# A change to a kernel

A Trainium2 kernel in raw Bass. Each change is traced through the code before it is run; then its result is given, and at the end why.

## The inputs

From the reference program:

~~~python
kernel_name = 'mk_hybrid_d1_jaxref_r4_6a0e86'
~~~

The reference program's inputs, by name, type and shape:

~~~text
L0_attn_a_x: float32 [4, 1024, 256]
L0_attn_a_w_qkv: float32 [768, 256]
L0_attn_a_w_gated: float32 [256, 256]
L0_attn_a_w_proj: float32 [256, 256]
L0_attn_a_gn_weight: float32 [256]
L0_attn_a_gn_bias: float32 [256]
L0_attn_b_time_maa_x: float32 [256]
L0_attn_b_time_maa_wkvrg: float32 [5, 256]
L0_attn_b_tm_w1: float32 [256, 160]
L0_attn_b_tm_w2: float32 [5, 32, 256]
L0_attn_b_time_decay: float32 [256]
L0_attn_b_td_w1: float32 [256, 64]
L0_attn_b_td_w2: float32 [64, 256]
L0_attn_b_time_faaaa: float32 [16, 16]
L0_attn_b_Wr: float32 [256, 256]
L0_attn_b_Wk: float32 [256, 256]
L0_attn_b_Wv: float32 [256, 256]
L0_attn_b_Wg: float32 [256, 256]
L0_attn_b_Wo: float32 [256, 256]
L0_attn_b_ln_w: float32 [256]
L0_attn_b_ln_b: float32 [256]
L0_ffn_Wg: float32 [8, 256]
L0_ffn_bg: float32 [8]
L0_ffn_w1: float32 [8, 512, 256]
L0_ffn_w2: float32 [8, 256, 256]
~~~

## The kernel

This version passes the check below. Parts that the changes do not touch are left out, as marked.

~~~python
from contextlib import ExitStack
import concourse.bass as bass
from concourse import mybir
ALU = mybir.AluOpType
ACT = mybir.ActivationFunctionType
F32 = mybir.dt.float32
BF16 = mybir.dt.bfloat16
AX = mybir.AxisListType.X
P = 128
C = 256
KT = C // P
B, T = 4, 1024
TILES = B * T // P
TPB = T // P
NH, HD = 16, 16
HPT = P // HD
EPS = 1e-5
BANK = 512
SPLIT = 1024
def one_pass(ap):
    return ap.bitcast(mybir.dt.float32r)
def moments(dve, stats, scratch, mean, vare, step, first, n):
    even, odd = stats[:, :, 0:3], stats[:, :, 3:6]
    total, apart, squares = scratch[:, 0, :], scratch[:, 1, :], scratch[:, 2, :]
    dve.tensor_tensor(total, even[:, :, 1], odd[:, :, 1], ALU.add).then_inc(step, 1)
    dve.tensor_tensor(apart, even[:, :, 1], odd[:, :, 1], ALU.subtract).then_inc(step, 1)
    dve.tensor_tensor(squares, even[:, :, 2], odd[:, :, 2], ALU.add).then_inc(step, 1)
    dve.wait_ge(step, first + 1)
    dve.tensor_scalar(mean, total, 0.5, None, ALU.mult).then_inc(step, 1)
    dve.wait_ge(step, first + 2)
    dve.tensor_tensor(apart, apart, apart, ALU.mult).then_inc(step, 1)
    dve.wait_ge(step, first + 3)
    dve.tensor_scalar(squares, squares, 1.0 / n, EPS, ALU.mult, ALU.add).then_inc(step, 1)
# ... lines 34 to 40 stand in the diff
        def ps(name, shape):
            return ctx.enter_context(nc.psum_tensor("ret_" + name, shape, F32))
        def sem(name):
            return ctx.enter_context(nc.semaphore("ret_" + name))
        PAIR = 2 * HD
# ... lines 46 to 51 stand in the diff
        rope_sin = sb("rope_sin", [P, TPB, 2 * C])
        ident = sb("ident", [P, P])
        causal = sb("causal", [P, P])
        par_of = sb("par_of", [P, 2])
        same_in_pair = sb("same_in_pair", [P, PAIR])
        head_mean = sb("head_mean", [P, P])
        gn_w = sb("gn_w", [P, KT])
        gn_b = sb("gn_b", [P, KT])
        expo = sb("expo", [P, TPB])
        stats = sb("stats", [P, TPB, 6])
        scratch = sb("scratch", [P, 3, TPB])
        mean = sb("mean", [P, TPB])
        vare = sb("vare", [P, TPB])
# ... lines 65 to 70 stand in the diff
        v = sb("v", [P, 2, C])
        v_heads = sb("v_heads", [P, 2, NH, PAIR])
        qkt = sb("qkt", [P, 2, 4, P])
        q_par = sb("q_par", [P, 2, KT, 2, P])
        probs = sb("probs", [P, GROUPS, KT, 2, P])
        state = sb("state", [P, KT, PAIR])
        state_add = sb("state_add", [P, KT, PAIR])
        yt = sb("yt", [P, 2, KT, T])
        silu_g = sb("silu_g", [P, 2, KT, T])
        ynorm = sb("ynorm", [P, KT, T])
        gn_stats = sb("gn_stats", [P, KT, 2, 6])
        gn_sum = sb("gn_sum", [P, KT])
        gn_dev = sb("gn_dev", [P, KT, 4])
        gn_dev_sum = sb("gn_dev_sum", [P, KT])
        gn_squares = sb("gn_squares", [P, KT])
        gn_var = sb("gn_var", [P, KT])
        gn_mean = sb("gn_mean", [P, KT])
        gn_vare = sb("gn_vare", [P, KT])
# ... lines 89 to 97 stand in the diff
        ps_xt, ps_v, ps_g = ps_xvg[:, 0:C], ps_xvg[:, 0:C], ps_xvg[:, C:2 * C]
        ps_qkt = ps("ps_qkt", [P, BANK])
        ps_state = ps_qkt[:, 0:KT * PAIR]
        ps_yp = ps("ps_yp", [P, BANK])
        ps_y = ps_yp[:, 0:C]
        first_loaded = sem("first_loaded")
        first_stats = sem("first_stats")
        first_moments = sem("first_moments")
        first_rstd = sem("first_rstd")
        first_consts_loaded = sem("first_consts_loaded")
        early_consts_loaded = sem("early_consts_loaded")
        next_consts_loaded = sem("next_consts_loaded")
        consts_loaded = sem("consts_loaded")
        zeroed = sem("zeroed")
        ln_stats = sem("ln_stats")
        ln_moments = sem("ln_moments")
        ln_rstd = sem("ln_rstd")
# ... lines 115 to 120 stand in the diff
        rope_parts = sem("rope_parts")
        rope_done = sem("rope_done")
        qkt_in_psum = sem("qkt_in_psum")
        qkt_ready = sem("qkt_ready")
        q_par_ready = sem("q_par_ready")
        score_in_psum = sem("score_in_psum")
        probs_ready = sem("probs_ready")
        y_in_psum = sem("y_in_psum")
        yt_ready = sem("yt_ready")
        state_in_psum = sem("state_in_psum")
        state_masked = sem("state_masked")
        state_ready = sem("state_ready")
        gate_in_psum = sem("gate_in_psum")
        gate_ready = sem("gate_ready")
        gn_half_stats = sem("gn_half_stats")
        gn_step = sem("gn_step")
        gn_sums = sem("gn_sums")
        gn_root = sem("gn_root")
        ynorm_ready = sem("ynorm_ready")
        gated_ready = sem("gated_ready")
        out_in_psum = sem("out_in_psum")
        x_added = sem("x_added")
        x_stats_ready = sem("x_stats_ready")
        w_raw_loaded = [sem(f"w_raw_loaded{n}") for n in range(2)]
        w_high_ready = sem("w_high_ready")
        w_low_ready = sem("w_low_ready")
        w_split_stored = [sem(f"w_split_stored{n}") for n in range(2)]
        raw_pieces = [d["f_w1"][:, 2 * e:2 * e + 2, k, :] for k in range(KT) for e in range(NE // 2)] + \
                     [d["f_w2"][:, 4 * e:4 * e + 4, k, :] for k in range(KT) for e in range(NE // 4)]
        PIECES = len(raw_pieces)
        first_consts = [(ident[:], d["ident"]), (w_qk[:], d["a_w_qk"])]
        early_consts = [(w_v[:], d["a_w_v"]), (rope_cos[:, 0, :], d["rope_cos"][:, 0, :]),
                        (rope_sin[:, 0, :], d["rope_sin"][:, 0, :]), (w_gate[:], d["a_w_gate"]), (par_of[:], d["par_of"])]
        next_consts = [(causal[:], d["causal"]), (same_in_pair[:], d["same_in_pair"]),
# ... lines 155 to 160 stand in the diff
        def states_before(i):
            return i - i // TPB
        def sums_before(i):
            return states_before(i) - (i + TPB - 1) // TPB
        def step_of(i):
            return i // TPB, i % TPB
        def pairs_before(i):
            b, t = step_of(min(i, TILES))
            return 0 if b == 0 else (b - 1) * PAIRS + max(0, min(t, TPB) - 5)
        def gn_read_before(i):
            b, t = step_of(min(i, TILES))
            if b == 0 or (b == 1 and t <= 2):
                return 0
            if t <= 2:
                return (b - 2) * GN_STEPS + 9
            return (b - 1) * GN_STEPS + (3 if t == 3 else 9)
        with nc.Block() as block:
            @block.sync
            def _(sp):
                sp.dma_start(x[:, 0:1, :], d["x"][:, 0:1, :]).then_inc(first_loaded, 16)
                for tile, array in first_consts:
                    sp.dma_start(tile, array).then_inc(first_consts_loaded, 16)
                sp.dma_start(x[:, 1:TPB, :], d["x"][:, 1:TPB, :]).then_inc(x_loaded, 16)
                for tile, array in early_consts:
                    sp.dma_start(tile, array).then_inc(early_consts_loaded, 16)
# ... lines 186 to 189 left out
                for b in range(1, B):
                    sp.wait_ge(x_loaded, b * 16)
                    sp.dma_start(x[:, b * TPB:(b + 1) * TPB, :], d["x"][:, b * TPB:(b + 1) * TPB, :]) \
                        .then_inc(x_loaded, 16)
                def load_piece(n):
# ... lines 195 to 197 left out
                    sp.dma_start(w_raw[:, n % 2, :].rearrange("p (e c) -> p e c", e=columns), raw_pieces[n]) \
# ... lines 199 to 201 left out
                for n in range(PIECES):
                    sp.wait_ge(w_low_ready, n + 1)
                    columns = slice(n % 2 * SPLIT, (n % 2 + 1) * SPLIT)
                    sp.dma_start(w_split[n // 2, 0][:, columns], w_high[:, n % 2, :]).then_inc(w_split_stored[n % 2], 16)
                    sp.dma_start(w_split[n // 2, 1][:, columns], w_low[:, n % 2, :]).then_inc(w_split_stored[n % 2], 16)
# ... lines 207 to 210 left out
                sp.wait_ge(x_loaded, 16 * B)
                sp.wait_ge(first_loaded, 16)
                sp.wait_ge(first_consts_loaded, 16 * len(first_consts))
                sp.wait_ge(early_consts_loaded, 16 * len(early_consts))
# ... lines 215 to 217 left out
            def _(pool):
# ... lines 219 to 224 left out
                def ln_root(b):
                    own = slice(1 if b == 0 else 0, TPB)
                    pool.wait_ge(ln_moments, (b + 1) * MOMENT_STEPS)
                    pool.tensor_tensor(rstd[:, own], vare[:, own], expo[:, own], ALU.pow).then_inc(ln_rstd, 1)
                def sum_rotation(i):
                    pool.wait_ge(rope_parts, (i + 1) * 3)
                    if i >= 2:
                        pool.wait_ge(y_in_psum, i - 1)
                    pool.tensor_tensor(roped[:, i % 2, :], rope_t1[:], rope_t2[:], ALU.add).then_inc(rope_done, 1)
                def sum_state(i):
                    pool.wait_ge(state_masked, states_before(i + 1))
                    pool.wait_ge(y_in_psum, i + 1)
                    pool.tensor_tensor(state[:], state[:], state_add[:], ALU.add).then_inc(state_ready, 1)
                def gn_inverse_root(b):
                    pool.wait_ge(gn_step, b * GN_STEPS + 9)
                    pool.tensor_tensor(gn_rstd[:], gn_vare[:], expo[:, 0:KT], ALU.pow).then_inc(gn_root, 1)
                def split_low(n):
# ... lines 242 to 247 stand in the diff
                ln_root(0)
                for i in range(TILES):
                    b, t = step_of(i)
                    if t == TPB - 2 and b < B - 1:
                        ln_root(b + 1)
# ... lines 253 to 258 stand in the diff
                        split_low(i // 2 - 3)
                sum_state(TILES - 2)
# ... lines 261 to 268 stand in the diff
                    b, t = step_of(i)
                    act.wait_ge(y_in_psum, i + 1)
                    act.activation(yt[:, b % 2, :, t * P:(t + 1) * P], ps_y.rearrange("p (k t) -> p k t", k=KT),
                                   ACT.Copy).then_inc(yt_ready, 1)
                def v_out(i):
                    act.wait_ge(v_in_psum, i + 1)
                    act.activation(v[:, i % 2, :], ps_v, ACT.Copy).then_inc(v_ready, 1)
                    for k in range(KT):
                        pairs = v_heads[:, i % 2, k * HPT:(k + 1) * HPT, :]
                        own = bass.AP(pairs.tensor, pairs.offset, [pairs.ap[0], [4 * HD, HPT // 2], [3 * HD, 2], [1, HD]])
                        act.activation(own, ps_v[:, k * P:(k + 1) * P].rearrange("p (n two e) -> p n two e", two=2, e=HD),
                                       ACT.Copy).then_inc(v_ready, 1)
                def gate_out(i):
                    b, t = step_of(i)
                    act.wait_ge(gate_in_psum, i + 1)
                    act.activation(silu_g[:, b % 2, :, t * P:(t + 1) * P], ps_g.rearrange("p (k t) -> p k t", k=KT),
                                   ACT.Silu).then_inc(gate_ready, 1)
                def qk_out(i):
                    act.wait_ge(qkt_in_psum, i + 1)
                    act.activation(qkt[:, i % 2, :, :], ps_qkt[:].rearrange("p (j t) -> p j t", j=4),
                                   ACT.Copy).then_inc(qkt_ready, 1)
                def split_high(n):
                    act.wait_ge(w_raw_loaded[n % 2], (n // 2 + 1) * 16)
                    if n >= 2:
                        act.wait_ge(w_split_stored[n % 2], n // 2 * 32)
                    act.activation(one_pass(w_high[:, n % 2, :]), w_raw[:, n % 2, :], ACT.Copy).then_inc(w_high_ready, 1)
                def normed(b, n):
                    act.wait_ge(gn_step, (b + 1) * GN_STEPS)
                    if b > 0:
                        act.wait_ge(out_in_psum, b * PAIRS)
                    for k in range(KT):
                        act.activation(ynorm[:, k, n * HALF:(n + 1) * HALF], yt[:, b % 2, k, n * HALF:(n + 1) * HALF],
                                       ACT.Identity, bias=gn_shift[:, k:k + 1], scale=gn_scale[:, k:k + 1]) \
                            .then_inc(ynorm_ready, 1)
                act.preload_act_table_set("silu_and_others")
                act.wait_ge(zeroed, 2)
# ... lines 305 to 310 stand in the diff
                    if b > 0 and t == 4:
                        normed(b - 1, 0)
                    gate_out(i)
                    qk_out(i)
                    if b > 0 and t == 4:
                        normed(b - 1, 1)
                    if 5 <= i < 5 + 2 * PIECES and i % 2 == 1:
                        split_high((i - 5) // 2)
                y_out(TILES - 2)
                y_out(TILES - 1)
                normed(B - 1, 0)
                normed(B - 1, 1)
            @block.tensor
            def _(pe):
                def transpose_x(i):
                    pe.wait_ge(xn_ready, i + 1)
                    if i >= 1:
                        pe.wait_ge(gate_ready, i)
                    for k in range(KT):
# ... lines 330 to 345 stand in the diff
                    for m in range(KT):
                        for k in range(KT):
                            mm = pe.matmul(ps_g[:, m * P:(m + 1) * P], w_gate[:, k, m * P:(m + 1) * P], xnt[:, i % 2, k, :],
                                           start=(k == 0), stop=(k == KT - 1))
                    mm.then_inc(gate_in_psum, 1)
                def transpose_qk(i):
                    pe.wait_ge(rope_done, i + 1)
                    if i >= 1:
                        pe.wait_ge(q_par_ready, i)
                        pe.wait_ge(state_masked, states_before(max(0, i - 1)))
                    for j in range(4):
                        mm = pe.transpose(ps_qkt[:, j * P:(j + 1) * P], roped[:, i % 2, j * P:(j + 1) * P], ident[:])
                    mm.then_inc(qkt_in_psum, 1)
                def scores(i):
                    pe.wait_ge(qkt_ready, i + 1)
                    pe.wait_ge(q_par_ready, i + 1)
                    if i >= 1:
                        pe.wait_ge(probs_ready, i)
# ... lines 364 to 420 left out
                pe.wait_ge(first_consts_loaded, 16 * len(first_consts))
# ... lines 422 to 458 left out
            def _(dve):
                def ln_statistics(b, tiles):
                    dve.wait_ge(x_loaded, (b + 1) * 16)
# ... lines 462 to 465 left out
                def ln_of_first():
                    dve.wait_ge(first_loaded, 16)
                    dve.bn_stats(stats[:, 0, :], x[:, 0, :]).then_inc(first_stats, 1)
                    dve.wait_ge(first_stats, 1)
                    moments(dve, stats[:, 0:1, :], scratch[:, :, 0:1], mean[:, 0:1], vare[:, 0:1], first_moments, 0, C)
                def ln_moments_of(b):
                    own = slice(1 if b == 0 else 0, TPB)
                    dve.wait_ge(ln_stats, (b + 1) * TPB - 1)
                    moments(dve, stats[:, own, :], scratch[:, :, own], mean[:, own], vare[:, own], ln_moments,
                            b * MOMENT_STEPS, C)
                def norm(i):
                    b, t = step_of(i)
                    if i == 0:
                        dve.wait_ge(first_rstd, 1)
                    elif i == 1 or t == 0:
                        dve.wait_ge(ln_rstd, b + 1)
                    if i >= 2:
# ... lines 483 to 488 stand in the diff
                    if i >= 1:
                        dve.wait_ge(rope_done, i)
                    pairs = ps_qk[:].rearrange("p (j two) -> p j two", two=2)
                    sin = rope_sin[:, t, :].rearrange("p (j two) -> p j two", two=2)
                    t2 = rope_t2[:].rearrange("p (j two) -> p j two", two=2)
                    dve.tensor_tensor(rope_t1[:], ps_qk[:], rope_cos[:, t, :], ALU.mult).then_inc(rope_parts, 1)
                    for e in range(2):
                        dve.tensor_tensor(t2[:, :, e], pairs[:, :, 1 - e], sin[:, :, e], ALU.mult) \
                            .then_inc(rope_parts, 1)
                def mask(i):
                    if i >= 1:
                        dve.wait_ge(y_in_psum, i)
                    dve.wait_ge(score_in_psum, i + 1)
                    dve.tensor_tensor(probs[:].rearrange("p g k h t -> p (g k h) t"),
                                      score[:].rearrange("p g (h t) -> p (g h) t", t=P),
                                      causal[:].unsqueeze(1).to_broadcast([P, NH, P]), ALU.mult).then_inc(probs_ready, 1)
                def spread_q(i):
# ... lines 506 to 536 left out
                def gn_variance(b):
# ... lines 538 to 540 left out
                    dve.tensor_tensor(gn_dev[:], parts[:, :, :, 1], gn_mean[:].unsqueeze(2).to_broadcast([P, KT, 4]),
                                      ALU.subtract).then_inc(gn_step, 1)
# ... lines 543 to 553 left out
                def gn_factors(b):
# ... lines 555 to 561 left out
                    dve.tensor_tensor(gn_shift[:], gn_b[:], gn_shift[:], ALU.subtract).then_inc(gn_step, 1)
# ... lines 563 to 573 left out
                def stats_of_out(b, pair):
                    dve.wait_ge(x_added, b * PAIRS + pair + 1)
                    for n in range(2):
                        i = b * TPB + 2 * pair + n
                        dve.bn_stats(x_stats[:, i, :], x[:, i, :]).then_inc(x_stats_ready, 1)
# ... lines 579 to 582 left out
                dve.wait_ge(early_consts_loaded, 16 * len(early_consts))
                for i in range(TILES):
# ... lines 585 to 603 left out
                        add_out(b - 1, t - 5, ps_yp[:])
                    if i >= 1:
                        mask(i - 1)
                    if b > 0 and t == TPB - 1:
                        add_out(b - 1, PAIRS - 1, ps_yp[:])
                    if b > 0 and t == 2:
                        gn_variance(b - 1)
                    if t == TPB - 2:
                        gn_half(b, 0)
                    if b > 0 and t == 1:
                        gn_half(b - 1, 1)
                        gn_statistics(b - 1)
                    if b > 0 and t == 3:
                        gn_factors(b - 1)
                    if b > 0 and t == 4:
                        gated(b - 1, 0)
                    if b > 0 and t >= 5:
                        stats_of_out(b - 1, t - 5)
# ... lines 622 to 627 stand in the diff
                        ln_statistics(b + 1, range(2 * (t - 2), 2 * (t - 2) + 2))
                add_state(TILES - 2)
                mask(TILES - 1)
                gn_half(B - 1, 1)
                gn_statistics(B - 1)
                gn_variance(B - 1)
                gn_vare_out(B - 1)
                gn_factors(B - 1)
                gated(B - 1, 0)
                gated(B - 1, 1)
                for pair in range(PAIRS):
                    add_out(B - 1, pair, score[:, pair, :])
                    stats_of_out(B - 1, pair)
                dve.wait_ge(x_stats_ready, TILES)
NE = 8
DIGIT = (NE - 1).bit_length()
FF = 256
TOPK = 2
TOKENS = TILES * P
UNROLL = 4
# ... lines 648 to 655 left out
def experts(nc, d, x, ln_stats, w_split, name, xn_rows, y_rows, xs_loaded, ys_stored, home, weight, rec_loaded, first_rows, out=None):
    with ExitStack() as ctx:
        def sb(n, shape, dt=F32):
            return ctx.enter_context(nc.sbuf_tensor(f"{name}_{n}", shape, dt))
        def ps(n, shape):
            return ctx.enter_context(nc.psum_tensor(f"{name}_{n}", shape, F32))
        semaphores = []
        def sem(n):
            semaphores.append(ctx.enter_context(nc.semaphore(f"{name}_{n}")))
            return semaphores[-1]
        CHOICES = TOPK * TILES
        E_COLUMNS = 2 * FF
        w1 = [[sb(f"w1_{part}{k}", [P, NE * E_COLUMNS]) for k in range(KT)] for part in ("high", "low")]
# ... lines 669 to 720 left out
        with ExitStack() as stage:
            def stage_sb(n, shape, dt=F32):
                return stage.enter_context(nc.sbuf_tensor(f"{name}_{n}", shape, dt))
# ... lines 724 to 726 left out
            xn_of = [home[:, n * STEP:(n + 1) * STEP].rearrange("p (u c) -> p u c", u=UNROLL) if n < AT_HOME
                     else xn_rest[:, n - AT_HOME, :, :] for n in range(TILES // UNROLL)]
            xnt = stage_sb("xnt", [P, 4, KT, UNROLL * P])
            logits_t = stage_sb("logits_t", [P, UNROLL * P])
        with ExitStack() as stage:
            at_row = home[:, 0:CHOICES * P // 2].bitcast(BF16).rearrange("p (i t two) -> p i t two", t=P, two=2)
# ... lines 733 to 741 left out
        if out is not None:
            BACK = TOPK * UNROLL * C
            back = [ap.rearrange("p (s u c) -> p s u c", s=TOPK, u=UNROLL)
                    for ap in (home[:, h * BACK:(h + 1) * BACK] for h in range(BACKS))]
# ... lines 746 to 750 left out
        ps_xt = [ps_t, ps_h]
# ... lines 752 to 762 left out
        xnt_ready = sem("xnt_ready")
# ... lines 764 to 792 left out
        first_loads = [(w1[part][k][:, half * 4 * E_COLUMNS:(half + 1) * 4 * E_COLUMNS], w_split[2 * k + half, part])
                       for part in range(2) for k in range(KT) for half in range(2)]
        second_loads = [(w2[k][:].rearrange("p (e s c) -> p e s c", e=NE, s=2)[:, :, part, :],
                         w_split[2 * KT + k, part].rearrange("p (e c) -> p e c", e=NE))
# ... lines 797 to 829 left out
        with nc.Block() as block:
            @block.sync
            def _(sp):
# ... lines 833 to 844 left out
                if out is None:
                    sp.wait_ge(choices_in_psum, 1)
                    sp.wait_ge(h_in_psum, 2 * UNROLL)
                    sp.dma_start(home[:, 0:width(B_WEIGHTS)], d["b_weights"]).then_inc(rec_loaded, 16)
                    sp.dma_start(home[:, width(B_WEIGHTS):REC_COLUMNS], d["b_shapes"]).then_inc(rec_loaded, 16)
                for u in range(SLOTS):
                    sp.wait_ge(ys_stored[u], 16 * len(range(u, NTILES, SLOTS)))
                if out is None:
                    for h in range(2):
                        for s, tile in enumerate(returned_rows(home)):
# ... lines 855 to 861 left out
                if out is not None:
# ... lines 863 to 904 left out
            def _(act):
                for n in range(STEPS):
# ... lines 907 to 909 left out
                    act.activation(xnt[:, n % 4, :, :], ps_xt[n % 2][:], ACT.Copy).then_inc(xnt_ready, 1)
                    if n % 4 == 3:
# ... lines 912 to 914 left out
                        act.activation(logits_t[:], ps_l[:], ACT.Copy).then_inc(logits_t_ready, 1)
                act.wait_ge(consts_loaded, 32)
                act.activation(count[:], count_f[:], ACT.Copy).then_inc(casts_ready, 1)
                act.activation(tri[:], tri_f[:], ACT.Copy).then_inc(casts_ready, 1)
                act.activation(number_table[:], count_f[:].unsqueeze(2).to_broadcast([P, P, 2]), ACT.Copy) \
# ... lines 920 to 924 left out
                for g in range(GROUPS):
                    act.wait_ge(tiles_marked, g + 1)
                    act.activation(number[:, 0, g * PAIRS:(g + 1) * PAIRS, :, :], in_its_tile[:, g % 2, :, :, :], ACT.Copy,
# ... lines 928 to 932 left out
                def y_half(n, u):
# ... lines 934 to 936 left out
                    act.activation(ys[:, n % SLOTS, :], ps_o[:, u % 2, 0:C], ACT.Copy).then_inc(y_half_out, 1)
                def act_high(n, u):
                    act.wait_ge(act_t_in_psum, n + 1)
                    act.activation(one_pass(act_t[:, u % 2, 0]), act_t_in_bank, ACT.Copy).then_inc(act_t_high, 1)
                def x_high(n, u):
                    act.wait_ge(xst_in_psum, n + 1)
                    act.activation(one_pass(xst[:, u % 2, 0]), xt_in_bank(u), ACT.Copy).then_inc(xst_high, 1)
# ... lines 944 to 960 left out
                for n in range(STEPS if out is not None else 0):
                    act.wait_ge(back_loaded[n % BACKS], (n // BACKS + 1) * 16 * TOPK)
                    for j in range(UNROLL):
                        returned = back[n % BACKS][:, 1, j, :]
                        act.activation(returned, returned, ACT.Copy,
                                       scale=weight[:, 1, n * UNROLL + j:n * UNROLL + j + 1]).then_inc(weighted, 1)
            @block.tensor
            def _(pe):
                pe.wait_ge(consts_loaded, 32)
                def transpose_norm(n):
                    pe.wait_ge(xn_ready, n + 1)
                    if n >= 2:
                        pe.wait_ge(xnt_ready, n - 1)
                    for j in range(UNROLL):
                        for k in range(KT):
                            mm = pe.transpose(ps_xt[n % 2][:, k, j * P:(j + 1) * P],
                                              xn_of[n][:, j, k * P:(k + 1) * P], ident[:])
                    mm.then_inc(xt_in_psum, 1)
                def gate_logits(n):
                    pe.wait_ge(xnt_ready, 4 * n + 4)
                    if n >= 1:
                        pe.wait_ge(logits_t_ready, n)
                    for k in range(KT):
                        for h in range(4):
                            mm = pe.matmul(ps_l[32 * h:32 * h + 32, :], w_gate[:, k, :], xnt[:, h, k, :],
# ... lines 986 to 1007 left out
                for n, mask in enumerate((tri, ones)):
# ... lines 1009 to 1024 left out
                def hidden(n, u, e):
                    pe.wait_ge(xst_ready, n + 1)
                    for part, w_part in ((0, 0), (1, 0), (0, 1)):
                        for k in range(KT):
                            mm = pe.matmul(ps_h[:, u % 2, :], one_pass(xst[:, u % 2, part, k, :]),
                                           one_pass(w1[w_part][k][:, bass.ds(e, E_COLUMNS)]),
# ... lines 1031 to 1039 left out
                def output(n, u, e):
# ... lines 1041 to 1043 left out
                    for k in range(KT):
                        w = w2[k][:, bass.ds(e, E_COLUMNS)]
                        pe.matmul(ps_o[:, u % 2, :], one_pass(act_t[:, u % 2, 0, k, :]), one_pass(w),
                                  start=(k == 0), stop=False)
                        mm = pe.matmul(ps_o[:, u % 2, 0:C], one_pass(act_t[:, u % 2, 1, k, :]), one_pass(w[:, 0:C]),
# ... lines 1049 to 1085 left out
            def _(dve):
# ... lines 1087 to 1095 left out
                for n in range(STEPS):
                    dve.wait_ge(ln_rstd, sum(first <= n for first in ROOTS))
                    for j in range(UNROLL):
                        i = n * UNROLL + j
                        op = dve.tensor_scalar(xn_of[n][:, j, :], x[:, i, :], mean[:, i:i + 1], rstd[:, i:i + 1],
                                               ALU.subtract, ALU.mult)
# ... lines 1102 to 1104 left out
                for n in range(ROUNDS):
# ... lines 1106 to 1138 left out
                    done(dve.tensor_tensor(gap[:, half], top[:, 1, half], top[:, 0, half], ALU.subtract))
# ... lines 1140 to 1149 left out
                done(dve.tensor_tensor(slot[:], running[:], counts, ALU.subtract))
# ... lines 1151 to 1159 left out
                done(dve.tensor_tensor(row_of[:], tiles_end[:], tiles_of[:], ALU.subtract))
# ... lines 1161 to 1178 left out
                done(dve.tensor_tensor(tile_row[:], place[:], in_tile[:], ALU.subtract))
# ... lines 1180 to 1216 left out
                done(dve.tensor_scalar(choice_at[:], choice[:], 1.0, 0.0, ALU.subtract, ALU.max))
                after(CHOICE_AT)
                done(dve.tensor_tensor(from_row[:], choice_at[:], second_at[:], ALU.subtract))
# ... lines 1220 to 1227 left out
                for n, k in enumerate(reversed(range(PACKS))):
# ... lines 1229 to 1247 left out
                def act_low(n, u):
                    dve.wait_ge(act_t_high, n + 1)
                    dve.tensor_tensor(one_pass(act_t[:, u % 2, 1]), act_t_in_bank, act_t[:, u % 2, 0], ALU.subtract) \
                        .then_inc(act_t_ready, 1)
                def x_low(n, u):
                    dve.wait_ge(xst_high, n + 1)
                    dve.tensor_tensor(one_pass(xst[:, u % 2, 1]), xt_in_bank(u), xst[:, u % 2, 0], ALU.subtract) \
                        .then_inc(xst_ready, 1)
# ... lines 1256 to 1258 left out
                def turn_of_loop(turn):
                    for n in range(turn * UNROLL, min((turn + 1) * UNROLL, NTILES)):
# ... lines 1261 to 1263 left out
                        if n + 2 < NTILES:
                            x_low(n + 2, (n + 2) % UNROLL)
                        if n >= LAG:
                            y_out(n - LAG, (n - LAG) % UNROLL)
                for n in range(2):
                    x_low(n, n)
# ... lines 1270 to 1274 left out
                for n in range(STEPS if out is not None else 0):
# ... lines 1276 to 1286 left out
                if out is not None:
# ... lines 1288 to 1298 left out
def returned_rows(home):
    return [home[:, REC_COLUMNS + s * 4 * C:REC_COLUMNS + (s + 1) * 4 * C].rearrange("p (i c) -> p i c", i=4) for s in range(TOPK)]
def columns_of(constants):
    return {n: slice(width(constants[:i]), width(constants[:i + 1])) for i, (n, _) in enumerate(constants)}
# ... lines 1303 to 1305 left out
TC = 512
# ... lines 1307 to 1309 left out
def recurrence(nc, d, x, x_stats, y_rows, home, weight, rec_loaded, first_rows, name="rec"):
    with ExitStack() as ctx:
        semaphores = []
        def sb(n, shape, dt=F32):
            return ctx.enter_context(nc.sbuf_tensor(f"{name}_{n}", shape, dt))
        def ps(n, shape):
            return ctx.enter_context(nc.psum_tensor(f"{name}_{n}", shape, F32))
        def sem(n):
            semaphores.append(ctx.enter_context(nc.semaphore(f"{name}_{n}")))
            return semaphores[-1]
# ... lines 1320 to 1327 left out
        def const(n):
            return home[:, at[n]]
        def by_half(n):
            return const(n).rearrange("p (k c) -> p k c", k=KT)
        ident, mean_m, same_head, earlier = const("ident"), const("head_mean"), const("same_head"), const("earlier")
# ... lines 1333 to 1336 left out
        tm_w2_g = home[0:2 * LORA, at["b_tm_w2_g"]]
# ... lines 1338 to 1347 left out
        xn, second_y = returned_rows(home)
        xnt = sb("xnt", [P, KT, TC + 1])
# ... lines 1350 to 1383 left out
        core = ps("core", [P, 4, BANK])
# ... lines 1385 to 1402 left out
        xnt_ready = sem("xnt_ready")
# ... lines 1404 to 1419 left out
        v_in_psum = sem("v_in_psum")
# ... lines 1421 to 1494 left out
        with nc.Block() as block:
            @block.sync
            def _(sp):
                for c in range(1, CHUNKS):
                    sp.wait_ge(xt_in_psum, c)
                    sp.wait_ge(ys_added, c * 2 * CT)
                    for s, tile in enumerate((xn, second_y)):
# ... lines 1502 to 1508 left out
            def _(pool):
# ... lines 1510 to 1524 left out
                def add_token(c, position, tile, kt):
                    pool.wait_ge(mix_scaled, c * MIXES + position)
                    pool.tensor_tensor(tile[:, kt, :], tile[:, kt, :], xnt[:, kt, 1:TC + 1], ALU.add).then_inc(mix_ready, 1)
# ... lines 1528 to 1587 left out
            def _(act):
# ... lines 1589 to 1596 left out
                def tokens(c):
                    last = no_token[:] if c % CPB == 0 else xnt[:, :, TC:TC + 1]
# ... lines 1599 to 1603 left out
                    act.activation(xnt[:, :, 0:1], last, ACT.Copy).then_inc(first_column, 1)
                    act.wait_ge(first_column, c + 1)
                    act.wait_ge(xt_in_psum, c + 1)
                    act.activation(xnt[:, :, 1:TC + 1].rearrange("p k (i t) -> p i k t", i=2),
                                   even[:].rearrange("p i (k t) -> p i k t", k=KT), ACT.Copy).then_inc(xnt_ready, 1)
# ... lines 1609 to 1626 left out
                def k_out(c):
                    act.wait_ge(k_in_psum, c + 1)
                    act.activation(k[:], even[:], ACT.Copy).then_inc(k_ready, 1)
                def r_out(c):
                    act.wait_ge(r_in_psum, c + 1)
                    act.activation(r[:], even[:], ACT.Copy).then_inc(r_ready, 1)
                def v_out(c):
                    act.wait_ge(v_in_psum, c + 1)
                    act.activation(v[:].rearrange("p i c -> p (i c)"), odd_columns, ACT.Copy).then_inc(v_ready, 1)
                def v_heads_out(c):
                    act.wait_ge(v_ready, c * 2 + 1)
                    act.activation(own_columns(v_flat, 0, CT * NH),
                                   v[:].rearrange("p i (n two e) -> p (i n) two e", two=2, e=HD), ACT.Copy).then_inc(v_ready, 1)
                def vt_out(c):
                    act.wait_ge(vt_in_psum, c + 1)
                    act.activation(vt[:].rearrange("p k (h t) -> p (k h) t", h=2), core[:, :, 0:Y0], ACT.Copy).then_inc(vt_ready, 1)
# ... lines 1643 to 1659 left out
                def copy(c, into, source):
                    act.activation(into, source, ACT.Copy).then_inc(k_copied, 1)
# ... lines 1662 to 1677 left out
                def parted(into, source):
                    for e in range(HEADS):
                        act.activation(into(e), source, ACT.Copy, scale=one_of[:, e:e + 1]).then_inc(r_parted, 1)
# ... lines 1681 to 1689 left out
                def mult_out(c):
# ... lines 1691 to 1695 left out
                    act.activation(s_mult[:, :, :, 1:SPC + 1], w[64][:].unsqueeze(2).to_broadcast([P, KT, PAIR, SPC]), ACT.Copy) \
                        .then_inc(s_mult_ready, 1)
                def k_rows_out(c):
# ... lines 1699 to 1701 left out
                    act.activation(k_rows.rearrange("p i c -> p (i c)"), even_columns, ACT.Copy).then_inc(k_rows_ready, 1)
                def y_raw(c, i):
# ... lines 1704 to 1711 left out
                    act.activation(y[:, :, i * P:(i + 1) * P].rearrange("p k (h t) -> p h k t", h=2),
                                   core[:, :, own].rearrange("p (h k) t -> p h k t", k=KT), ACT.Copy).then_inc(y_out, 1)
# ... lines 1714 to 1772 left out
            def _(pe):
# ... lines 1774 to 1790 left out
                def hiddens(c):
                    if c == 0:
                        pe.wait_ge(xnt_ready, 1)
# ... lines 1794 to 1809 left out
                def deltas_wv_0(c):
# ... lines 1811 to 1814 left out
                    else:
                        pe.wait_ge(xnt_ready, 1)
# ... lines 1817 to 1855 left out
                def values(c):
# ... lines 1857 to 1866 left out
                    mm.then_inc(v_in_psum, 1)
# ... lines 1868 to 1885 left out
                def near_0(c):
# ... lines 1887 to 1889 left out
                    else:
                        pe.wait_ge(xnt_ready, min(2, CHUNKS))
# ... lines 1892 to 2005 left out
                def variance(c):
                    pe.wait_ge(square_ready, c + 1)
                    if c + 2 < CHUNKS:
                        pe.wait_ge(xnt_ready, c + 3)
# ... lines 2010 to 2100 left out
            def _(dve):
# ... lines 2102 to 2202 left out
                def token_shift(c):
                    dve.wait_ge(xnt_ready, c + 1)
                    if c >= 1:
                        dve.wait_ge(mix_scaled, c * MIXES)
                    dve.tensor_tensor(sx[:], xnt[:, :, 0:TC], xnt[:, :, 1:TC + 1], ALU.subtract).then_inc(sx_ready, 1)
                def mix_x(c):
# ... lines 2209 to 2211 left out
                    for kt in range(KT):
                        dve.scalar_tensor_tensor(mixed["w"][:, kt, :], sx[:, kt, :], maa_x[:, kt:kt + 1], xnt[:, kt, 1:TC + 1],
# ... lines 2214 to 2219 left out
                def mix_wv(c):
                    if c >= 1:
                        dve.wait_ge(v_in_psum, c)
# ... lines 2223 to 2277 left out
                def last_out(c, h):
# ... lines 2279 to 2286 left out
                    for i in range(first, first + CT // 2):
                        dve.bn_stats(x_stats[:, i, :], x[:, i, :]).then_inc(x_stats_ready, 1)
# ... lines 2289 to 2292 left out
                def stats_of_out(c):
                    dve.wait_ge(x_added, c + 1)
                    for i in range(c * CT, (c + 1) * CT):
                        dve.bn_stats(x_stats[:, i, :], x[:, i, :]).then_inc(x_stats_ready, 1)
# ... lines 2297 to 2306 left out
                def stats_of_x(c, half):
                    for i in range(half * CT // 2, (half + 1) * CT // 2):
                        dve.wait_ge(ys_added, c * 2 * CT + CT + i + 1)
                        dve.bn_stats(x_stats[:, c * CT + i, :], x[:, c * CT + i, :]).then_inc(first_stats, 1)
                def first_half(h):
                    half = range(h * CT // 2, (h + 1) * CT // 2)
                    dve.wait_ge(first_rows[h], 32)
                    for s, tile in enumerate((xn, second_y)):
# ... lines 2315 to 2319 left out
                    for i in half:
                        dve.wait_ge(ys_added, h * CT + CT // 2 + i - half[0] + 1)
                        dve.bn_stats(x_stats[:, i, :], x[:, i, :]).then_inc(first_stats, 1)
                    dve.wait_ge(first_stats, (h + 1) * CT // 2)
                    own, first = slice(half[0], half[-1] + 1), h * (MOMENT_STEPS + 1)
                    moments(dve, x_stats[:, own, :], scratch[:, :, own], mean[:, own], vare[:, own], first_moments, first, C)
                    dve.wait_ge(first_moments, first + MOMENT_STEPS)
                    dve.tensor_scalar(mean[:, own], mean[:, own], -1.0, None, ALU.mult).then_inc(first_moments, 1)
                def moments_of_x(c):
# ... lines 2329 to 2334 left out
                    moments(dve, x_stats[:, c * CT:(c + 1) * CT, :], scratch, mean[:], vare[:], ln_moments, first, C)
# ... lines 2336 to 2442 left out
    both = []
# ... lines 2444 to 2513 left out
    return {"f_route": _packed(F_ROUTE, out)}
_NAMES = ["L0_attn_a_x", "L0_attn_a_w_qkv", "L0_attn_a_w_gated", "L0_attn_a_w_proj", "L0_attn_a_gn_weight",
          "L0_attn_a_gn_bias", "L0_attn_b_time_maa_x", "L0_attn_b_time_maa_wkvrg", "L0_attn_b_tm_w1",
          "L0_attn_b_tm_w2", "L0_attn_b_time_decay", "L0_attn_b_td_w1", "L0_attn_b_td_w2", "L0_attn_b_time_faaaa",
          "L0_attn_b_Wr", "L0_attn_b_Wk", "L0_attn_b_Wv", "L0_attn_b_Wg", "L0_attn_b_Wo", "L0_attn_b_ln_w",
          "L0_attn_b_ln_b", "L0_ffn_Wg", "L0_ffn_bg", "L0_ffn_w1", "L0_ffn_w2"]
def program(nc, d, out):
    xn_rows = nc.dram_tensor("xn_rows", (TOKENS, C), F32, kind="Internal").ap()
    y_rows = nc.dram_tensor("y_rows", (Y_ROWS, C), F32, kind="Internal").ap()
    w_split = nc.dram_tensor("w_split", (3 * KT, 2, P, 2 * SPLIT), F32, kind="Internal").ap()
    with ExitStack() as ctx:
        x = ctx.enter_context(nc.sbuf_tensor("x", [P, TILES, C], F32))
        x_loaded = ctx.enter_context(nc.semaphore("x_loaded"))
        moves = {layer: [[ctx.enter_context(nc.semaphore(f"{layer}_{n}{u}")) for u in range(SLOTS)]
                         for n in ("xs_loaded", "ys_stored")] for layer in ("ffn1", "ffn2")}
        x_stats = ctx.enter_context(nc.sbuf_tensor("x_stats", [P, TILES, 6], F32))
        weight = ctx.enter_context(nc.sbuf_tensor("weight", [P, TOPK, TILES], F32))
# ... lines 2531 to 2537 stand in the diff
def kernel(**inputs):
    import numpy as np
    import concourse.bacc as bacc
    from concourse.bass_utils import run_bass_kernel_spmd
    arrays = {**_laid_out({n: inputs[n] for n in _NAMES}), **_shape_constants(), **_route_constants()}
    nc = bacc.Bacc("TRN2", target_bir_lowering=False, num_devices=1)
    d = {n: nc.dram_tensor("in_" + n, a.shape, F32, kind="ExternalInput").ap() for n, a in arrays.items()}
    out = nc.dram_tensor("out", (P, TILES, C), F32, kind="ExternalOutput").ap()
    program(nc, d, out)
    got = run_bass_kernel_spmd(nc, [{"in_" + n: a for n, a in arrays.items()}], core_ids=[0])
    return np.ascontiguousarray(got.results[0]["out"].transpose(1, 0, 2)).reshape(B, T, C)
~~~

## The check

Each version is built for the chip and then run in the instruction-level simulator with its race detector on. The run must end, and the outputs must be finite and agree with the reference within bounds. A version can fail by a data race, a semaphore race, a deadlock, NaN or inf, wrong values, a read of memory that it has not written, or a refusal by the build. The simulator fills memory that was never written with NaN and refuses most reads of bytes that still belong to an earlier tile.

## Change 1, to the kernel above

~~~diff
--- before.py
+++ after.py
@@ -34,7 +34,7 @@
     dve.wait_ge(step, first + 6)
     dve.scalar_tensor_tensor(vare, apart, 0.25, squares, ALU.mult, ALU.add).then_inc(step, 1)
 MOMENT_STEPS = 7
-def retention(nc, d, x, x_loaded, x_stats, w_split):
+def retention(nc, d, x, x_loaded, x_stats, w_split, home):
     with ExitStack() as ctx:
         def sb(name, shape, dt=F32):
             return ctx.enter_context(nc.sbuf_tensor("ret_" + name, shape, dt))
@@ -46,6 +46,8 @@
         GROUPS = P // PAIR
         w_qk = sb("w_qk", [P, KT, 2 * C])
         w_v = sb("w_v", [P, KT, C])
+        qk_high, qk_low = (sb(f"qk_{n}", [P, KT, 2 * C]) for n in ("high", "low"))
+        v_high, v_low = (sb(f"v_{n}", [P, KT, C]) for n in ("high", "low"))
         w_gate = sb("w_gate", [P, KT, C])
         w_proj = sb("w_proj", [P, KT, C])
         rope_cos = sb("rope_cos", [P, TPB, 2 * C])
@@ -65,6 +67,8 @@
         rstd = sb("rstd", [P, TPB])
         xn = sb("xn", [P, 2, C])
         xnt = sb("xnt", [P, 2, KT, P])
+        xnt_high = sb("xnt_high", [P, 2, KT, P])
+        xnt_low = sb("xnt_low", [P, 2, KT, P])
         roped = sb("roped", [P, 2, 2 * C])
         rope_t1 = sb("rope_t1", [P, 2 * C])
         rope_t2 = sb("rope_t2", [P, 2 * C])
@@ -89,9 +93,7 @@
         gn_rstd = sb("gn_rstd", [P, KT])
         gn_scale = sb("gn_scale", [P, KT])
         gn_shift = sb("gn_shift", [P, KT])
-        w_raw = sb("w_raw", [P, 2, SPLIT])
-        w_high = sb("w_high", [P, 2, SPLIT])
-        w_low = sb("w_low", [P, 2, SPLIT])
+        w_raw, w_high, w_low = (home[:, n * 2 * SPLIT:(n + 1) * 2 * SPLIT].rearrange("p (n c) -> p n c", n=2) for n in range(3))
         score = ps("score", [P, GROUPS, BANK])
         ps_qk = ps("ps_qk", [P, BANK])
         ps_xvg = ps("ps_xvg", [P, BANK])
@@ -115,6 +117,10 @@
         xn_ready = sem("xn_ready")
         xt_in_psum = sem("xt_in_psum")
         xnt_ready = sem("xnt_ready")
+        xnt_high_ready = sem("xnt_high_ready")
+        xnt_low_ready = sem("xnt_low_ready")
+        qkv_high_ready = sem("qkv_high_ready")
+        qkv_low_ready = sem("qkv_low_ready")
         qk_in_psum = sem("qk_in_psum")
         v_in_psum = sem("v_in_psum")
         v_ready = sem("v_ready")
@@ -155,6 +161,7 @@
                        (rope_cos[:, 1, :], d["rope_cos"][:, 1, :]), (rope_sin[:, 1, :], d["rope_sin"][:, 1, :])]
         consts = [(rope_cos[:, 2:, :], d["rope_cos"][:, 2:, :]), (rope_sin[:, 2:, :], d["rope_sin"][:, 2:, :]),
                   (head_mean[:], d["head_mean"]), (gn_w[:], d["a_gn_w"]), (gn_b[:], d["a_gn_b"]), (w_proj[:], d["a_w_proj"])]
+        WHOLE = 2
         HALF = T // 2
         PAIRS = TPB // 2
         GN_STEPS = 12
@@ -242,6 +249,10 @@
                     pool.wait_ge(w_high_ready, n + 1)
                     pool.tensor_tensor(one_pass(w_low[:, n % 2, :]), w_raw[:, n % 2, :], w_high[:, n % 2, :],
                                        ALU.subtract).then_inc(w_low_ready, 1)
+                def split_weights_low():
+                    pool.wait_ge(qkv_high_ready, 2)
+                    pool.tensor_tensor(one_pass(qk_low[:]), w_qk[:], qk_high[:], ALU.subtract).then_inc(qkv_low_ready, 1)
+                    pool.tensor_tensor(one_pass(v_low[:]), w_v[:], v_high[:], ALU.subtract).then_inc(qkv_low_ready, 1)
                 def state_of(i):
                     return i >= 0 and i % TPB not in (0, TPB - 1)
                 ln_root_first()
@@ -253,6 +264,8 @@
                     if state_of(i - 2):
                         sum_state(i - 2)
                     sum_rotation(i)
+                    if i == 0:
+                        split_weights_low()
                     if t == 3 and b > 0:
                         gn_inverse_root(b - 1)
                     if 6 <= i < 6 + 2 * PIECES and i % 2 == 0:
@@ -261,8 +274,16 @@
                 gn_inverse_root(B - 1)
             @block.scalar
             def _(act):
+                def split_weights_high():
+                    act.wait_ge(first_consts_loaded, 16 * len(first_consts))
+                    act.wait_ge(early_consts_loaded, 16 * len(early_consts))
+                    act.activation(one_pass(qk_high[:]), w_qk[:], ACT.Copy).then_inc(qkv_high_ready, 1)
+                    act.activation(one_pass(v_high[:]), w_v[:], ACT.Copy).then_inc(qkv_high_ready, 1)
                 def x_transposed(i):
                     act.wait_ge(xt_in_psum, i + 1)
+                    if i >= WHOLE:
+                        act.activation(one_pass(xnt_high[:, i % 2, :, :]), ps_xt.rearrange("p (k t) -> p k t", k=KT), ACT.Copy) \
+                            .then_inc(xnt_high_ready, 1)
                     act.activation(xnt[:, i % 2, :, :], ps_xt.rearrange("p (k t) -> p k t", k=KT), ACT.Copy) \
                         .then_inc(xnt_ready, 1)
                 def y_out(i):
@@ -305,6 +326,8 @@
                 for i in range(TILES):
                     b, t = step_of(i)
                     x_transposed(i)
+                    if i == 0:
+                        split_weights_high()
                     if i >= 2:
                         y_out(i - 2)
                     v_out(i)
@@ -330,16 +353,35 @@
                         mm = pe.transpose(ps_xt[:, k * P:(k + 1) * P], xn[:, i % 2, k * P:(k + 1) * P], ident[:])
                     mm.then_inc(xt_in_psum, 1)
                 def project(i):
-                    pe.wait_ge(xnt_ready, i + 1)
                     if i >= 1:
                         pe.wait_ge(rope_parts, i * 3)
+                    if i < WHOLE:
+                        pe.wait_ge(xnt_ready, i + 1)
+                        for k in range(KT):
+                            mm = pe.matmul(ps_qk[:], xnt[:, i % 2, k, :], w_qk[:, k, :], start=(k == 0), stop=(k == KT - 1))
+                        mm.then_inc(qk_in_psum, 1)
+                        if i == 0:
+                            pe.wait_ge(early_consts_loaded, 16 * len(early_consts))
+                        for k in range(KT):
+                            mm = pe.matmul(ps_v, xnt[:, i % 2, k, :], w_v[:, k, :], start=(k == 0), stop=(k == KT - 1))
+                        mm.then_inc(v_in_psum, 1)
+                        return
+                    pe.wait_ge(qkv_low_ready, 2)
+                    pe.wait_ge(xnt_high_ready, i - WHOLE + 1)
+                    high, low = xnt_high[:, i % 2, :, :], xnt_low[:, i % 2, :, :]
+                    for w in (qk_high, qk_low):
+                        for k in range(KT):
+                            pe.matmul(ps_qk[:], one_pass(high[:, k, :]), one_pass(w[:, k, :]), start=(w is qk_high and k == 0),
+                                      stop=False)
+                    pe.wait_ge(xnt_low_ready, i - WHOLE + 1)
                     for k in range(KT):
-                        mm = pe.matmul(ps_qk[:], xnt[:, i % 2, k, :], w_qk[:, k, :], start=(k == 0), stop=(k == KT - 1))
+                        mm = pe.matmul(ps_qk[:], one_pass(low[:, k, :]), one_pass(qk_high[:, k, :]), start=False, stop=(k == KT - 1))
                     mm.then_inc(qk_in_psum, 1)
-                    if i == 0:
-                        pe.wait_ge(early_consts_loaded, 16 * len(early_consts))
-                    for k in range(KT):
-                        mm = pe.matmul(ps_v, xnt[:, i % 2, k, :], w_v[:, k, :], start=(k == 0), stop=(k == KT - 1))
+                    pe.wait_ge(xnt_ready, i + 1)
+                    for n, (x_part, w) in enumerate(((low, v_high), (high, v_high), (high, v_low))):
+                        for k in range(KT):
+                            mm = pe.matmul(ps_v, one_pass(x_part[:, k, :]), one_pass(w[:, k, :]), start=(n + k == 0),
+                                           stop=(n == 2 and k == KT - 1))
                     mm.then_inc(v_in_psum, 1)
                 def gate(i):
                     pe.wait_ge(v_ready, (i + 1) * 3)
@@ -483,6 +525,10 @@
                         dve.wait_ge(xt_in_psum, i - 1)
                     dve.tensor_scalar(xn[:, i % 2, :], x[:, i, :], mean[:, t:t + 1], rstd[:, t:t + 1],
                                       ALU.subtract, ALU.mult).then_inc(xn_ready, 1)
+                def x_low(i):
+                    dve.wait_ge(xnt_high_ready, i - WHOLE + 1)
+                    dve.tensor_tensor(one_pass(xnt_low[:, i % 2, :, :]), ps_xt.rearrange("p (k t) -> p k t", k=KT),
+                                      xnt_high[:, i % 2, :, :], ALU.subtract).then_inc(xnt_low_ready, 1)
                 def rotate(i):
                     t = i % TPB
                     dve.wait_ge(qk_in_psum, i + 1)
@@ -622,6 +668,8 @@
                     if b > 0 and t == TPB - 1:
                         stats_of_out(b - 1, PAIRS - 1)
                     spread_q(i)
+                    if WHOLE <= i + 1 < TILES:
+                        x_low(i + 1)
                     if b > 0 and t == 4:
                         gated(b - 1, 1)
                     if 2 <= t < 2 + TPB // 2 and b < B - 1:
@@ -2531,7 +2579,7 @@
         home = ctx.enter_context(nc.sbuf_tensor("home", [P, HOME], F32))
         rec_loaded = ctx.enter_context(nc.semaphore("rec_loaded"))
         first_rows = [ctx.enter_context(nc.semaphore(f"first_rows{h}")) for h in range(2)]
-        retention(nc, d, x, x_loaded, x_stats, w_split)
+        retention(nc, d, x, x_loaded, x_stats, w_split, home)
         experts(nc, d, x, x_stats, w_split, "ffn1", xn_rows, y_rows, *moves["ffn1"], home, weight, rec_loaded, first_rows)
         recurrence(nc, d, x, x_stats, y_rows, home, weight, rec_loaded, first_rows)
         experts(nc, d, x, x_stats, w_split, "ffn2", xn_rows, y_rows, *moves["ffn2"], home, weight, rec_loaded, first_rows, out=out)
~~~

### Trace

1. The hunks in order.
   - `retention` gains a parameter `home`.
   - New SBUF buffers: `qk_high`, `qk_low` (each [P, 2, 512]) and `v_high`, `v_low` (each [P, 2, 256]).
   - New SBUF buffers `xnt_high`, `xnt_low` (each [P, 2, 2, 128]).
   - `w_raw`, `w_high`, `w_low` become views of `home`, columns 0 to 6143.
   - Four semaphores are added, and `WHOLE = 2`.
   - Pool gets `split_weights_low`, called after `sum_rotation(0)`.
   - ACT gets `split_weights_high` after `x_transposed(0)`, and a second read of `ps_xt` per tile from i = 2.
   - PE `project` takes a three-product form from i = 2, writing `ps_qk` and `ps_v`.
   - DVE gets `x_low(i + 1)` after `spread_q(i)`, reading `ps_xt`.
   - The caller passes `home`.

2. Space. The three removed buffers held 2 × 1024 × 4 bytes each, 24 KiB in all. Added are 2 × 4096 (qk) + 2 × 2048 (v) + 2 × 2048 (xnt) = 16 KiB. The retention stage shrinks by 8 KiB, so SBUF does not grow.

3. Do the `home` views have the right shape, and do they fit? Each slice of 2 × SPLIT = 2048 columns becomes [P, 2, 1024], so `w_raw[:, n % 2, :]` indexes as before. The value of `HOME` is not printed. Other uses of `home` are large: `BACK` alone is 2048 columns per slot, and `returned_rows` takes another 2048 past `REC_COLUMNS`. `home` is opened in `program` before `retention`, so it exists. The lines that would use `home` earlier are not visible, and `retention` is the first call that receives it.

4. Weight split at i = 0. ACT waits on `first_consts_loaded` and `early_consts_loaded` in full. It then writes `qk_high` and `v_high`, bringing `qkv_high_ready` to 2. Pool waits for 2, then writes both low parts, bringing `qkv_low_ready` to 2. Could this stall the first tile? ACT's waits are on SP's DMAs only. Pool reaches the split after `sum_rotation(0)`, which needs `rope_parts` 3 from tile 0, and tile 0 uses the unsplit `w_qk`. `project(2)` waits for `qkv_low_ready` 2, and nothing on that path needs tile 2. No cycle appears here.

5. Operand rules. ACT, DVE and Pool write the split parts through `one_pass`, so every float32r matmul operand has a producer of that type. Pool's operands `w_qk`, `qk_high`, `qk_low` and the v trio are all SBUF. DVE's `x_low` has one PSUM input, `ps_xt`, and one SBUF input. That keeps to the Trainium skill's PSUM limit of one PSUM tensor input per VectorE instruction. The `ps_qk` product is 512 fp32 columns, one whole bank; `ps_v` is 256.

6. Accumulation flags in `project(2)`. For `ps_qk`, only `qk_high` with k = 0 starts. Five more matmuls accumulate, and the last, low × `qk_high` with k = 1, stops. For `ps_v`, n + k == 0 starts once and n = 2, k = 1 stops. The `ps_v` start clears bits over the whole `ps_xvg` bank, but `ps_g` of the previous tile is finished: `transpose_x(i)` waited for `gate_ready` i. Both groups sum high·high + high·low + low·high, so only the tiny low·low term is dropped.

7. Slot reuse, i = 4 in slot 0. ACT overwrites `xnt_high[:, 0]` after `xt_in_psum` 5. `transpose_x(4)` needs `gate_ready` 4, which follows gate(3) on PE and so comes after `project(2)`. The skill's PSUM page says matmuls complete in program order. The DVE read of slot 0 in `x_low(2)` precedes `xnt_low_ready` 1, which `project(2)` awaited. `xnt_low[:, 0]` is covered by the same chain. At the end, `x_low(31)` is called at i = 30, and `xnt_high_ready` reaches 30 = 31 − 2 + 1.

8. Deadlock at DVE `x_low(3)`, placed in iteration 2. It needs ACT's `x_transposed(3)`, hence PE's `transpose_x(3)`, hence `xn_ready` 4 and `gate_ready` 3. ACT's iteration 2 (v, gate, qk) needs only PE and DVE work up to `rotate(2)`. `y_out(1)` comes after `x_transposed(3)` on ACT. The place of `norm(i + 1)` in the DVE loop and the order of the PE loop are not printed, so no deadlock can be shown. At t = 4, `gated(b - 1, 1)` stays after `x_low`, and ACT's `normed` calls wait on `gn_step` and `out_in_psum`. The `gn_factors` part ran at t = 3.

9. PSUM bank of `ps_xt`. For tile i ≥ 2, ACT issues two activations that both read `ps_xt`. The first ends with `.then_inc(xnt_high_ready, 1)`, the second with `.then_inc(xnt_ready, 1)`. DVE's new line is `dve.wait_ge(xnt_high_ready, i - WHOLE + 1)`, followed by a `tensor_tensor` reading `ps_xt`. Is the DVE read ordered with the second ACT read? For i = 2, `xnt_high_ready` becomes 1 when the first activation completes. ACT's next instruction then reads all 256 columns of `ps_xvg` on all 128 partitions, while DVE, released by the same increment, reads the same columns. DVE does not wait on `xnt_ready`, and ACT does not wait on `xnt_low_ready`. Neither read is ordered against the other.

10. Does a pair of reads matter? The skill's PSUM page says that ScalarE and VectorE on one bank and quadrant at once raise a collision. It includes reads against reads, and says colliding readers mostly get wrong data. Both reads cover all four quadrants of one bank. It recurs on each tile from 2 to 31 whenever DVE has already reached `x_low`.

11. Could DVE always be late? `x_low(i + 1)` stands after `spread_q(i)`. On a tile where DVE has finished that work, it sits in the wait and starts as the increment lands, exactly when the second activation begins. No printed line prevents this.

12. PE on the same bank. `ps_v` is written only after `xnt_low_ready` and `xnt_ready` are both met, so PE overlaps neither read. `ps_qk` is a different bank and is protected by `rope_parts`.

13. Weighing. The weights, slots, flags and sizes close. What stays open is the unordered ACT and DVE access to the `ps_xvg` bank, which the printed waits leave concurrent. Whether the race detector reports a pair of reads is the uncertain point; a detector that counts only conflicts with a write would let this version pass. The forecast is a PSUM bank conflict between the `xnt` copy and `x_low`, first at tile 2.

Verdict before the run: it fails with a data race (chance of passing: 45 in 100).

### Result

The version failed with a data race.

~~~text
PsumBankConflict: PSUM bank conflict (core 0): DVE READ(ret_ps_xvg) and the earlier Activation READ(ret_ps_xvg) both use PSUM bank 5, partitions 0-31, and nothing orders them: the earlier instruction is Activation instruction #16 and engine DVE is only synchronized with Activation instructions through #15.
Prior Instruction I-389 : ACT Activation out=[dt.float32@ret_xnt_set:[[512, 128], [1, 256]]] in=[dt.float32@ret_ps_xvg_set:[[512, 128], [1, 256]], 0, 1, 0] func=ActivationFunctionType.Copy  update:S[ret_xnt_ready]++1
Current Instruction I-3604 : DVE TensorTensor wait:S[ret_xnt_high_ready]>=1 out=[dt.float32r@ret_xnt_low_set:[[512, 128], [1, 256]]] in=[dt.float32@ret_ps_xvg_set:[[512, 128], [1, 256]], dt.float32@ret_xnt_high_set:[[512, 128], [1, 256]]] op=AluOpType.subtract  update:S[ret_xnt_low_ready]++1
~~~

## Trying a fix

Step 9 found it: Activation #16 is tile 2's copy into `xnt`, and DVE's `wait:S[ret_xnt_high_ready]>=1` covers only #15, so bank 5 gets two unordered reads. `x_low` must also wait for `xnt_ready`, since that copy is ACT's last read of `ps_xt`.

~~~diff
--- before.py
+++ after.py
@@ -528,4 +528,5 @@
                 def x_low(i):
                     dve.wait_ge(xnt_high_ready, i - WHOLE + 1)
+                    dve.wait_ge(xnt_ready, i + 1)
                     dve.tensor_tensor(one_pass(xnt_low[:, i % 2, :, :]), ps_xt.rearrange("p (k t) -> p k t", k=KT),
                                       xnt_high[:, i % 2, :, :], ALU.subtract).then_inc(xnt_low_ready, 1)
~~~

`xnt_ready` rises once per tile from 0, so i + 1 counts tile i's copy. ACT issues that copy directly behind the high part with no wait between, so no new cycle arises. PE still writes `ps_v` only after `xnt_low_ready`, and ACT's `v_out` follows that. The left-out loop orders on PE and DVE could still hide a deadlock of `x_low(i + 1)`, and the `home` views a size fault; both look less likely than a pass. Chance of passing: 84 in 100.

The patched version passed the check.

The pass confirms that the wait cures the fault: DVE's read of `ps_xt` now follows both ACT reads. The patched version was not run on a chip. Given up is the overlap of `x_low` with the `xnt` copy. Swapping the two activations in `x_transposed` would order the same reads, untested. The forecast's "PE still writes `ps_v` only after `xnt_low_ready`" is false for tiles 0 and 1, which wait for `xnt_ready`.

## Why change 1 failed

The rule, from the Trainium skill's PSUM page, is that two engines on one bank and quadrant at once collide, reads against reads included.

Before the change ACT alone read `ps_xt`, and DVE had no part in it. PE's next transpose into it waited for `gate_ready`, which ACT raises later in its order.

A chip would be harmed if the reads overlap in time: that page reports error 1004 and mostly wrong data.

The trace in hindsight. The forecast was right. Step 9 decided it, and step 10 supplied the rule for reads.

Step 8 is false in "needs only PE and DVE work up to `rotate(2)`": `transpose_qk` waits on `rope_done`, which Pool's `sum_rotation` increments, so Pool work is needed too. Step 9's "reads all 256 columns of `ps_xvg`" is false: that tensor has BANK = 512 columns, and `ps_xt` is the first 256.

Step 12's claim that `ps_v` is written only after both `xnt_low_ready` and `xnt_ready` holds from tile 2 on; `project` waits for `xnt_ready` alone on tiles 0 and 1, which have no `x_low`.

Step 13's open doubt, whether a pair of reads is reported, is settled by the message: both accesses are READ. Step 3 rests on the unprinted `HOME`, and step 8 leaves the DVE and PE loop orders open; the patched version built, ran to its end and passed, so neither hid a fault that the check finds.

To carry over. When a change makes a second engine read or write a PSUM bank, check that every access the first engine makes to the same bank and quadrants is ordered either before or after it, reads too: a wait on the increment of the first of two reads does not order the second.
